# Attention pass: ScalarE evacuates each head's numerator and denominator, with softmax division, hi/lo split and output projection run in groups of heads

A Trainium2 kernel in raw Bass, reviewed for correctness before it was run.

## The reference

~~~python
import numpy as np
import jax
import jax.numpy as jnp
def _softmax(x, axis=-1):
    return jax.nn.softmax(x, axis=axis)
def _gelu(x):
    return jax.nn.gelu(x, approximate=True)
def _silu(x):
    return jax.nn.silu(x)
def _sigmoid(x):
    return jax.nn.sigmoid(x)
def _layernorm(x, axis=-1, eps=1e-05):
    m = jnp.mean(x, axis=axis, keepdims=True)
    v = jnp.var(x, axis=axis, keepdims=True)
    return (x - m) / jnp.sqrt(v + eps)
def _scatter_add(tgt, idx, src, axis=0):
    return tgt.at[idx].add(src)
def _segment_sum(src, seg, n):
    return jax.ops.segment_sum(src, seg, n)
kernel_name = 'mk_decoder_postln_d1_seqx_r4_1e8efe'
def setup_inputs(seed: int=0):
    np.random.seed(seed)
    _w = jnp.asarray
    def _rec_inputs():
        import jax
        import jax.numpy as jnp
        _rk = jax.random.key(seed)
        x = 7.22e-05 + 1 * jax.random.normal(jax.random.fold_in(_rk, 1), (16, 112, 1024), jnp.float32)
        _lenS = 112 - jax.random.randint(jax.random.fold_in(_rk, 7), (16,), 0, max(1, 112 // 4) + 1, jnp.int32)
        _lenS2 = 375 - jax.random.randint(jax.random.fold_in(_rk, 8), (16,), 0, max(1, 375 // 4) + 1, jnp.int32)
        _ctx_4096P = jax.random.normal(jax.random.fold_in(_rk, 11), (16, 16, 1024), jnp.float32)
        _ctx_4096c = jax.random.dirichlet(jax.random.fold_in(_rk, 511), 0.3 * jnp.ones((16,), jnp.float32), (16, 375))
        _ctx_4096t = jnp.einsum('bsk,bkd->bsd', _ctx_4096c, _ctx_4096P)
        _ctx_4096t = _ctx_4096t * jax.lax.rsqrt(jnp.mean(jnp.square(_ctx_4096t)) + 1e-12) * 0.953939
        ctx_4096 = 4.13588e-05 + 0.999923 * (_ctx_4096t + 0.3 * jax.random.normal(jax.random.fold_in(_rk, 611), (16, 375, 1024), jnp.float32))
        return (x, ctx_4096)
    x, ctx_4096 = _rec_inputs()
    def _L0_attn_setup():
        import jax, jax.numpy as jnp
        import numpy as np
        K_FACTOR = 0.5
        key = jax.random.key(seed)
        k1, k2, k3, k4 = jax.random.split(key, 4)
        B, S, H, I = (1, 512, 1024, 2752)
        x = jax.random.normal(k1, (B, S, H), dtype=jnp.float32)
        w_gate = jax.random.normal(k2, (I, H), dtype=jnp.float32) * 0.02
        w_up = jax.random.normal(k3, (I, H), dtype=jnp.float32) * 0.02
        w_down = jax.random.normal(k4, (H, I), dtype=jnp.float32) * 0.02
        return {'x': x, 'w_gate': w_gate, 'w_up': w_up, 'w_down': w_down}
    _L0_attn_all = _L0_attn_setup()
    _L0_attn_in = {k: v for k, v in _L0_attn_all.items() if k in ('w_gate', 'w_up', 'w_down')}
    del _L0_attn_all
    def _L0_xattn_setup():
        import jax, jax.numpy as jnp
        import numpy as np
        DIM = 1024
        NUM_HEADS = 32
        NUM_KV_HEADS = 8
        HEAD_DIM = DIM // NUM_HEADS
        KV_DIM = DIM // (NUM_HEADS // NUM_KV_HEADS)
        B, S = (1, 512)
        key = jax.random.key(seed)
        ks = jax.random.split(key, 7)
        w_scale = DIM ** (-0.5)
        return {'query': jax.random.normal(ks[0], (B, S, DIM), jnp.float32), 'key': jax.random.normal(ks[1], (B, S, DIM), jnp.float32), 'value': jax.random.normal(ks[2], (B, S, DIM), jnp.float32), 'Wq': jax.random.normal(ks[3], (DIM, DIM), jnp.float32) * w_scale, 'Wk': jax.random.normal(ks[4], (DIM, KV_DIM), jnp.float32) * w_scale, 'Wv': jax.random.normal(ks[5], (DIM, KV_DIM), jnp.float32) * w_scale, 'Wo': jax.random.normal(ks[6], (DIM, DIM), jnp.float32) * w_scale}
    _L0_xattn_all = _L0_xattn_setup()
    _L0_xattn_in = {k: v for k, v in _L0_xattn_all.items() if k in ('Wq', 'Wk', 'Wv', 'Wo')}
    del _L0_xattn_all
    def _L0_ffn_setup():
        import jax, jax.numpy as jnp
        import numpy as np
        IN_FEATURES = 1024
        OUT_FEATURES = 1024
        GROUP_SIZE = 128
        PACKED_COLS = IN_FEATURES // 8
        GROUP_COUNT = IN_FEATURES // GROUP_SIZE
        def _dequantize(qweight, qscale, qzeros):
            out_f, packed_cols = qweight.shape
            in_f = packed_cols * 8
            shifts = jnp.arange(0, 32, 4, dtype=jnp.int32)
            w_int = (qweight[:, :, None] >> shifts & 15).reshape(out_f, in_f).astype(jnp.float32)
            w_int = w_int[:, :IN_FEATURES]
            gids = jnp.arange(IN_FEATURES, dtype=jnp.int32) // GROUP_SIZE
            scales = qscale[gids].T
            zeros = qzeros[gids].astype(jnp.float32).T
            return (w_int - zeros) * scales
        key = jax.random.key(seed)
        k1, k2, k3, k4 = jax.random.split(key, 4)
        x = jax.random.normal(k1, (4, 512, IN_FEATURES), dtype=jnp.float32)
        qweight = jax.random.randint(k2, (OUT_FEATURES, PACKED_COLS), jnp.iinfo(jnp.int32).min, jnp.iinfo(jnp.int32).max, dtype=jnp.int32)
        qscale = (jax.random.uniform(k3, (GROUP_COUNT, OUT_FEATURES), dtype=jnp.float32) + 0.5) * 0.01
        qzeros = jax.random.randint(k4, (GROUP_COUNT, OUT_FEATURES), 0, 16, dtype=jnp.int32)
        return {'x': x, 'qweight': qweight, 'qscale': qscale, 'qzeros': qzeros}
    _L0_ffn_all = _L0_ffn_setup()
    _L0_ffn_in = {k: v for k, v in _L0_ffn_all.items() if k in ('qweight', 'qscale', 'qzeros')}
    del _L0_ffn_all
    return {'x': x, 'ctx_4096': ctx_4096, 'L0_attn_w_gate': _L0_attn_in['w_gate'], 'L0_attn_w_up': _L0_attn_in['w_up'], 'L0_attn_w_down': _L0_attn_in['w_down'], 'L0_xattn_Wq': _L0_xattn_in['Wq'], 'L0_xattn_Wk': _L0_xattn_in['Wk'], 'L0_xattn_Wv': _L0_xattn_in['Wv'], 'L0_xattn_Wo': _L0_xattn_in['Wo'], 'L0_ffn_qweight': _L0_ffn_in['qweight'], 'L0_ffn_qscale': _L0_ffn_in['qscale'], 'L0_ffn_qzeros': _L0_ffn_in['qzeros']}
def reference(x, ctx_4096, L0_attn_w_gate, L0_attn_w_up, L0_attn_w_down, L0_xattn_Wq, L0_xattn_Wk, L0_xattn_Wv, L0_xattn_Wo, L0_ffn_qweight, L0_ffn_qscale, L0_ffn_qzeros):
    import jax
    import jax.numpy as jnp
    def _L0_attn_ref(x, w_gate, w_up, w_down):
        import jax, jax.numpy as jnp
        import numpy as np
        K_FACTOR = 0.5
        s = jax.nn.silu(jnp.einsum('bsh,ih->bsi', x, w_gate))
        B, S, I = s.shape
        k = int(K_FACTOR * I)
        _, idx = jax.lax.top_k(-jnp.abs(s), k)
        flat = s.reshape(B * S, I)
        rows = jnp.arange(B * S)[:, None]
        flat = flat.at[rows, idx.reshape(B * S, k)].set(0.0)
        s = flat.reshape(B, S, I)
        s = s * jnp.einsum('bsh,ih->bsi', x, w_up)
        return jnp.einsum('bsi,hi->bsh', s, w_down)
    def _L0_xattn_ref(query, key, value, Wq, Wk, Wv, Wo):
        import jax, jax.numpy as jnp
        import numpy as np
        DIM = 1024
        NUM_HEADS = 32
        NUM_KV_HEADS = 8
        HEAD_DIM = DIM // NUM_HEADS
        KV_DIM = DIM // (NUM_HEADS // NUM_KV_HEADS)
        B, S = (1, 512)
        b, sq, _ = query.shape
        _, sk, _ = key.shape
        rep = NUM_HEADS // NUM_KV_HEADS
        q = (query @ Wq).reshape(b, sq, NUM_HEADS, HEAD_DIM).transpose(0, 2, 1, 3)
        k = (key @ Wk).reshape(b, sk, NUM_KV_HEADS, HEAD_DIM).transpose(0, 2, 1, 3)
        v = (value @ Wv).reshape(b, sk, NUM_KV_HEADS, HEAD_DIM).transpose(0, 2, 1, 3)
        k = jnp.repeat(k, rep, axis=1)
        v = jnp.repeat(v, rep, axis=1)
        scale = HEAD_DIM ** (-0.5)
        scores = jnp.einsum('bhqd,bhkd->bhqk', q, k) * scale
        probs = jax.nn.softmax(scores, axis=-1)
        out = jnp.einsum('bhqk,bhkd->bhqd', probs, v)
        out = out.transpose(0, 2, 1, 3).reshape(b, sq, DIM)
        return out @ Wo
    def _L0_ffn_ref(x, qweight, qscale, qzeros):
        import jax, jax.numpy as jnp
        import numpy as np
        IN_FEATURES = 1024
        OUT_FEATURES = 1024
        GROUP_SIZE = 128
        PACKED_COLS = IN_FEATURES // 8
        GROUP_COUNT = IN_FEATURES // GROUP_SIZE
        def _dequantize(qweight, qscale, qzeros):
            out_f, packed_cols = qweight.shape
            in_f = packed_cols * 8
            shifts = jnp.arange(0, 32, 4, dtype=jnp.int32)
            w_int = (qweight[:, :, None] >> shifts & 15).reshape(out_f, in_f).astype(jnp.float32)
            w_int = w_int[:, :IN_FEATURES]
            gids = jnp.arange(IN_FEATURES, dtype=jnp.int32) // GROUP_SIZE
            scales = qscale[gids].T
            zeros = qzeros[gids].astype(jnp.float32).T
            return (w_int - zeros) * scales
        w = _dequantize(qweight, qscale, qzeros).astype(jnp.bfloat16)
        y = jnp.einsum('bsi,oi->bso', x.astype(jnp.bfloat16), w)
        return y.astype(x.dtype)
    x = _layernorm(x + _L0_attn_ref(x, L0_attn_w_gate, L0_attn_w_up, L0_attn_w_down), axis=-1)
    x = _layernorm(x + _L0_xattn_ref(x, ctx_4096, ctx_4096, L0_xattn_Wq, L0_xattn_Wk, L0_xattn_Wv, L0_xattn_Wo), axis=-1)
    x = _layernorm(x + _L0_ffn_ref(x, L0_ffn_qweight, L0_ffn_qscale, L0_ffn_qzeros), axis=-1)
    return x
_drawn_inputs = setup_inputs
def setup_inputs(seed=0):
    import zlib
    import numpy as np
    out = dict(_drawn_inputs(seed))
    spreads = {}
    factors = {}
    for name, (base, spread) in spreads.items():
        noise = np.random.default_rng([zlib.crc32(name.encode()), seed]).standard_normal(out[name].shape)
        drawn = base * np.exp(spread * noise) if base else spread * noise
        out[name] = jnp.asarray(drawn.astype(out[name].dtype))
    for name, factor in factors.items():
        out[name] = (out[name] * factor).astype(out[name].dtype)
    return out
~~~

## The kernel before

This version passed the check below.

Parts that the change does not touch are left out, as marked.

~~~python
from contextlib import ExitStack
import concourse.bass as bass
from concourse import mybir
F32 = mybir.dt.float32
F32R = mybir.dt.float32r
BF16 = mybir.dt.bfloat16
I32 = mybir.dt.int32
I16 = mybir.dt.int16
ALU = mybir.AluOpType
ACT = mybir.ActivationFunctionType
AX_X = mybir.AxisListType.X
P = 128
B, S, D = 16, 112, 1024
C = 375
CP = C + 1
I = 2752
KD = D // P
MI = (I + P - 1) // P
MI_FULL = I // P
TAIL = I - MI_FULL * P
ZEROED = I // 2
G, GB = 4, 4
T = GB * S
H, KV, HD = 32, 8, 32
REP = H // KV
KT = 3
KN = C // KT
VW = 3 * HD
SCALE = float(HD) ** -0.5
EPS = 1e-5
QG = 128
NQ = D // QG
class Bufs:
    def __init__(self, nc, ctx, tag):
        self.nc, self.ctx, self.tag = nc, ctx, tag
    def sb(self, name, shape, dt):
        return self.ctx.enter_context(self.nc.sbuf_tensor(f"{self.tag}_{name}", shape, dt))
    def ps(self, name, shape, dt):
        return self.ctx.enter_context(self.nc.psum_tensor(f"{self.tag}_{name}", shape, dt))
    def sem(self, name):
        return self.ctx.enter_context(self.nc.semaphore(f"{self.tag}_{name}"))
# ... lines 42 to 45 left out
def dequant_pass(nc, q_weight, q_scale, q_zero, ident_b, w3_dram):
    with ExitStack() as ctx:
# ... lines 48 to 92 left out
        def _(act):
            for k in range(KD):
                act.wait_ge(tr, k + 1)
                nc.scalar.copy(w_io[:, k, :], pt[k % 2][:].rearrange("p o c -> p (o c)")).then_inc(copied, 1)
def context_pass(nc, ctx_t, w_kv, kd, vd):
    KVD = KV * HD
    NB = 5
    with ExitStack() as ctx:
# ... lines 101 to 116 left out
        PAIRS = B // 2
# ... lines 118 to 142 left out
        def _(act):
            act.wait_ge(w_loaded, 16)
            nc.scalar.copy(w_hi[:], w_raw[:]).then_inc(w_hi_done, 1)
            with act.Fori(0, PAIRS) as i:
                for p in range(2):
                    act.wait_ge(loaded[p], 16 * i + 16)
                    act.wait_ge(used, 2 * i + p + 1)
                    nc.scalar.copy(c_hi[p][:], c_raw[p][:]).then_inc(hi_done, 1)
        @block.gpsimd
        def _(pool):
            pool.sem_inc(lo_done, 2)
            for p in range(2):
                nc.gpsimd.memset(c_raw[p][:, :, C:CP], 0.0).then_inc(pads, 1)
                nc.gpsimd.memset(v_out[p][:, :, :, HD:VW], 1.0).then_inc(pads, 1)
            pool.wait_ge(w_hi_done, 1)
            nc.gpsimd.tensor_tensor(w_lo[:], w_raw[:], w_hi[:].bitcast(F32), ALU.subtract).then_inc(w_split, 1)
            with pool.Fori(0, PAIRS) as i:
                for p in range(2):
# ... lines 161 to 164 left out
        def _(pe):
            pe.sem_inc(used, 2)
            pe.wait_ge(w_split, 1)
            with pe.Fori(0, PAIRS) as i:
                for p in range(2):
                    pe.wait_ge(lo_done, 2 * i + p + 3)
                    for j in range(2):
                        pe.wait_ge(evac, NB * (2 * i + p) + j + 1)
                        for k in range(KD):
                            w = slice(j * P, (j + 1) * P)
                            last = matmul3(nc, pk[j][:, 0:CP], w_hi[:, k, w], w_lo[:, k, w],
                                           c_hi[p][:, k, :], c_lo[p][:, k, :], k == 0, k == KD - 1)
                        last.then_inc(proj, 1)
                    for t in range(KT):
                        pe.wait_ge(evac, NB * (2 * i + p) + 3 + t)
                        for k in range(KD):
                            c = slice(t * KN, (t + 1) * KN)
                            last = matmul3(nc, pv[t][0:KN, 0:KVD], c_hi[p][:, k, c], c_lo[p][:, k, c],
                                           w_hi[:, k, KVD:], w_lo[:, k, KVD:], k == 0, k == KD - 1)
                        last.then_inc(proj, 1)
                    pe.drain().then_inc(used, 1)
        @block.vector
        def _(dve):
            dve.sem_inc(evac, NB)
            dve.wait_ge(pads, 4)
            with dve.Fori(0, PAIRS) as i:
                for p in range(2):
                    dve.wait_ge(stored[p], 32 * i + 1)
                    for j in range(2):
                        dve.wait_ge(proj, NB * (2 * i + p) + j + 1)
                        nc.vector.tensor_copy(k_out[p][:, j, 0, :], pk[j][:, 0:CP])
                        dve.drain()
                        nc.vector.tensor_tensor(k_out[p][:, j, 1, :], pk[j][:, 0:CP],
                                                k_out[p][:, j, 0, :].bitcast(F32), ALU.subtract).then_inc(evac, 1)
                    for t in range(KT):
                        dve.wait_ge(proj, NB * (2 * i + p) + 3 + t)
                        nc.vector.tensor_copy(v_out[p][:, t, :, 0:HD],
                                              pv[t][0:KN, 0:KVD].rearrange("p (v d) -> p v d", d=HD)).then_inc(evac, 1)
class Selection:
    AIM = ZEROED + 3.5
    GAINS = (1.0, 1.0, 0.7, 0.5, 0.4, 0.25)
    MEDIAN = 0.7526
    DENSITY = 1903.0
    SAMPLE = 512
# ... lines 209 to 308 left out
def gated_pass(nc, x_t, w_gu, w_d, w_d_tail, ident_f, ident_b, y_dram):
    DC = 3
    N_CH = 2 * MI + KD * DC
    RAW, SPL = 4, 2
    N_EV = 2 * MI + KD
    SPLIT_AT = {KD + 2: 2 * MI + 2, 2 * KD + 2: 2 * MI + 3}
    with ExitStack() as ctx:
# ... lines 316 to 329 left out
        with nc.sbuf_tensor("gp_act", [P, MI, T], F32) as act_t, nc.sbuf_tensor("gp_keys", [S, GB, I], F32) as keys:
            pass
        with nc.sbuf_tensor("gp_h_hi", [P, MI, T], F32R) as h_hi, nc.sbuf_tensor("gp_h_lo", [P, MI, T], F32R) as h_lo:
# ... lines 333 to 343 left out
        block = ctx.enter_context(nc.Block())
        def rows(t):
            return P if t < MI_FULL else TAIL
        def tiles(c):
# ... lines 348 to 353 left out
        def _(sp):
# ... lines 355 to 362 left out
            with sp.Fori(0, G) as g:
                load_x(g)
                for c in range(N_CH):
                    slot, sem = raw[c % RAW], raw_loaded[c % RAW]
                    sp.wait_ge(lo_done, N_CH * g + c + 1)
                    if c < 2 * MI:
                        n = rows(c % MI)
                        sp.dma_start(slot[:, :, 0:n], w_gu[c // MI, :, :, (c % MI) * P:(c % MI) * P + n]
                                     if n < P else w_gu[c // MI, :, :, (c % MI) * P:(c % MI + 1) * P]).then_inc(sem, 16)
                    else:
                        j, cc = divmod(c - 2 * MI, DC)
                        full = [t for t in tiles(cc) if t < MI_FULL]
                        sp.dma_start(slot[:, 0:len(full), :], w_d[j, :, full[0]:full[-1] + 1, :]).then_inc(sem, 16)
                        if cc == DC - 1:
                            sp.dma_start(slot[0:TAIL, len(full), :], w_d_tail[j]).then_inc(sem, 16)
                            if j >= 2:
                                store_y(g, j - 2)
# ... lines 380 to 392 left out
        def _(act):
            act.sem_inc(evac, 2)
            act.sem_inc(keyed, 2)
            with act.Fori(0, G) as g:
                def split_hi(c):
                    act.wait_ge(raw_loaded[c % RAW], sums[c % RAW] * g + upto[c])
                    act.wait_ge(used, N_CH * g + c + 1)
# ... lines 400 to 402 left out
                def make_keys(t):
                    n = rows(t)
                    act.wait_ge(turned, MI * g + t + 1)
                    nc.scalar.activation(keys[:, :, t * P:t * P + n], ptr[t % 2][:, :, 0:n],
                                         ACT.Abs).then_inc(keyed, 1)
                act.wait_ge(x_loaded, 16 * g + 16)
                act.wait_ge(used, N_CH * g + 2)
                for k in range(KD):
                    nc.scalar.copy(x_hi[:, k, :], x_raw[:, k, :]).then_inc(x_hi_done, 1)
                split_hi(0)
                split_hi(1)
# ... lines 414 to 421 left out
                for c in range(MI, 2 * MI):
                    n = rows(c - MI)
                    act.wait_ge(used, N_CH * g + c + 3)
                    act.wait_ge(up_mul, MI * g + c - MI + 1)
                    nc.scalar.copy(up[c % 2][0:n, :], acc[c % 2][0:n, 0:T]).then_inc(evac, 1)
                    split_hi(c + 2)
                for t in range(MI):
                    n = rows(t)
                    act.wait_ge(masked, MI * g + t + 3)
                    nc.scalar.copy(h_hi[0:n, t, :], h[t % 2][0:n, :]).then_inc(h_hi_done, 1)
                    if t in SPLIT_AT:
                        split_hi(SPLIT_AT[t])
                for j in range(KD):
# ... lines 435 to 439 left out
                    act.wait_ge(y_stored[j % 2], 16 * (KD // 2) * g + 16 * (j // 2) + 1)
                    nc.scalar.copy(y[j % 2][:], acc[j % 2][:, 0:T]).then_inc(evac, 1)
        @block.gpsimd
        def _(pool):
# ... lines 444 to 446 left out
            pool.sem_inc(h_lo_done, 2)
            nc.gpsimd.memset(act_t[TAIL:P, MI - 1, :], 0.0).then_inc(pads, 1)
            pool.wait_ge(pads, 1)
            nc.gpsimd.memset(keep[:, :, I:], 0.0).then_inc(pads, 1)
            pool.wait_ge(pads, 2)
            with pool.Fori(0, G) as g:
# ... lines 453 to 463 left out
                for c in range(2 * MI):
                    split_lo(c + 2)
                    if c >= MI:
                        t, n = c - MI, rows(c - MI)
                        pool.wait_ge(evac, N_EV * g + c + 3)
                        nc.gpsimd.tensor_tensor(act_t[0:n, t, :], act_t[0:n, t, :], up[c % 2][0:n, :],
                                                ALU.mult).then_inc(up_mul, 1)
                for t in range(MI):
                    n = rows(t)
# ... lines 473 to 480 left out
        def _(dve):
# ... lines 482 to 484 left out
            with dve.Fori(0, G) as g:
# ... lines 486 to 490 left out
                for t in range(MI):
                    n = rows(t)
                    dve.wait_ge(masks, MI * g + t + 1)
                    dve.wait_ge(up_mul, MI * g + t + 3)
                    dve.wait_ge(h_lo_done, MI * g + t + 1)
                    nc.vector.tensor_tensor(h[t % 2][0:n, :], act_t[0:n, t, :],
                                            pmk[t % 2][0:n].rearrange("p b s -> p (b s)"),
                                            ALU.mult).then_inc(masked, 1)
        @block.tensor
        def _(pe):
            pe.sem_inc(used, SPL)
            pe.wait_ge(pads, 2)
            with pe.Fori(0, G) as g:
                def turn(t):
                    pe.wait_ge(evac, N_EV * g + t + 3)
                    pe.wait_ge(keyed, MI * g + t + 1)
                    for b in range(GB):
                        last = nc.tensor.transpose(ptr[t % 2][:, b, :], act_t[:, t, b * S:(b + 1) * S], ident_f[:])
                    last.then_inc(turned, 1)
                def turn_mask(t):
                    pe.wait_ge(masked, MI * g + t + 1)
# ... lines 512 to 516 left out
                for c in range(2 * MI):
                    n = rows(c % MI)
                    pe.wait_ge(lo_done, N_CH * g + c + RAW + 1)
                    pe.wait_ge(evac, N_EV * g + c + 1)
# ... lines 521 to 529 left out
                for j in range(KD):
                    pe.wait_ge(evac, N_EV * g + 2 * MI + j + 1)
                    for cc in range(DC):
                        c = 2 * MI + DC * j + cc
                        pe.wait_ge(lo_done, N_CH * g + c + RAW + 1)
                        for t in tiles(cc):
                            n, s = rows(t), t - KD * cc
                            if j == 0:
                                if t + 2 < MI:
# ... lines 539 to 543 left out
def layer_norm(nc, dve, src, stats, mv, var_eps, rstd, dst, ready, rooted, value):
# ... lines 545 to 550 left out
    dve.wait_ge(rooted, value)
    return nc.vector.tensor_scalar(dst, src, mv[:, 0:1], rstd[:, 0:1], ALU.subtract, ALU.mult)
def query_pass(nc, x_tok, y_dram, w_q, ident_f, y1_dram, qd):
    with ExitStack() as ctx:
# ... lines 555 to 572 left out
        names = ("w_loaded", "w_hi_done", "w_split", "loaded", "tok", "added", "ready", "rooted", "normed",
                 "turned", "t_hi", "t_lo", "proj", "q_hi", "q_lo", "y1_stored", "half")
        (w_loaded, w_hi_done, w_split, loaded, tok, added, ready, rooted, normed,
         turned, t_hi, t_lo, proj, q_hi, q_lo, y1_stored, half) = (m.sem(n) for n in names)
        q_stored = [m.sem(f"q_stored{i}") for i in range(2)]
        block = ctx.enter_context(nc.Block())
        @block.sync
        def _(sp):
            for s in (y1_stored, *q_stored):
                sp.sem_inc(s, 1)
            sp.dma_start(wq_raw[:], w_q).then_inc(w_loaded, 16)
            with sp.Fori(0, G) as g:
# ... lines 585 to 596 left out
            for s in q_stored:
                sp.wait_ge(s, 16 * G * KV + 1)
        @block.gpsimd
        def _(pool):
            nc.gpsimd.memset(neg_half[:], -0.5).then_inc(half, 1)
            pool.wait_ge(w_hi_done, 1)
            nc.gpsimd.tensor_tensor(wq_lo[:], wq_raw[:], wq_hi[:].bitcast(F32), ALU.subtract).then_inc(w_split, 1)
            pool.wait_ge(half, 1)
            with pool.Fori(0, B) as n:
                pool.wait_ge(ready, n + 1)
                nc.gpsimd.tensor_tensor(rstd[:], var_eps[:], neg_half[:], ALU.pow).then_inc(rooted, 1)
        @block.scalar
        def _(act):
            act.wait_ge(w_loaded, 16)
            nc.scalar.copy(wq_hi[:], wq_raw[:]).then_inc(w_hi_done, 1)
            with act.Fori(0, G) as g:
                for b in range(GB):
                    for i in range(2):
                        act.wait_ge(turned, 2 * GB * g + 2 * b + i + 1)
                        if b == 0 and i == 0:
                            act.wait_ge(proj, KV * g + 1)
                        nc.scalar.copy(y1_hi[:, 4 * i:4 * i + 4, b * S:(b + 1) * S],
                                       p_turn[i][:, :, 0:S]).then_inc(t_hi, 1)
                for j in range(KV):
                    act.wait_ge(proj, KV * g + j + 2)
                    act.wait_ge(q_stored[j % 2], 16 * KV * g + 32 * (j // 2) + 1)
                    nc.scalar.copy(q_out[j % 2][:, 0, :], p_q[j % 2][:, 0:T]).then_inc(q_hi, 1)
        @block.vector
        def _(dve):
            dve.sem_inc(t_lo, 2)
            dve.sem_inc(q_lo, 2)
            dve.sem_inc(added, 1)
            with dve.Fori(0, G) as g:
                def lo_part(b):
# ... lines 631 to 650 left out
        def _(pe):
            pe.sem_inc(proj, 1)
            pe.wait_ge(w_split, 1)
            with pe.Fori(0, G) as g:
# ... lines 655 to 662 left out
                for b in range(GB):
# ... lines 664 to 666 left out
                    for i in range(2):
                        pe.wait_ge(t_lo, 2 * GB * g + 2 * b + i + 1)
                        for k in range(4):
                            kk = 4 * i + k
                            last = nc.tensor.transpose(p_turn[i][:, k, 0:S], y1[:, b, kk * P:(kk + 1) * P],
                                                       ident_f[0:S, 0:S])
                        last.then_inc(turned, 1)
                pe.wait_ge(t_lo, 2 * GB * g + 2 * GB + 2)
                for j in range(KV):
                    pe.wait_ge(q_lo, KV * g + j + 1)
                    for k in range(KD):
                        w = slice(j * P, (j + 1) * P)
                        last = matmul3(nc, p_q[j % 2][:, 0:T], wq_hi[:, k, w], wq_lo[:, k, w],
                                       y1_hi[:, k, :], y1_lo[:, k, :], k == 0, k == KD - 1)
                    last.then_inc(proj, 1)
def attention_pass(nc, kd, vd, qd, y1_dram, w_o, w3_dram, ident_f, out):
    STACK = 3 * HD
    KR = STACK + 2
    with ExitStack() as ctx:
        m = Bufs(nc, ctx, "ap")
        qs = [m.sb(f"qs{i}", [KR, REP, KV, S], F32R) for i in range(2)]
        ks = [m.sb(f"ks{i}", [KR, 2, 4, CP], F32R) for i in range(2)]
        vs = [m.sb(f"vs{i}", [KN, KT, KV, VW], F32) for i in range(2)]
        y1 = [m.sb(f"y1{i}", [S, D], F32) for i in range(2)]
        probs = [m.sb(f"probs{i}", [KN, KT, T], F32) for i in range(2)]
        wo_raw = [m.sb(f"wo_raw{i}", [P, D], F32) for i in range(2)]
        wo_hi = m.sb("wo_hi", [P, KD, D], F32R)
        wo_lo = m.sb("wo_lo", [P, KD, D], F32R)
        w3 = m.sb("w3", [P, KD, D], BF16)
        n_max = m.sb("n_max", [S, H], F32)
        nm_hi = m.sb("nm_hi", [H, S], F32R)
        nm_lo = m.sb("nm_lo", [H, S], F32R)
        recip = m.sb("recip", [HD, T], F32)
        o_t = m.sb("o_t", [P, KD, S], F32)
        o_hi = m.sb("o_hi", [P, KD, S], F32R)
        o_lo = m.sb("o_lo", [P, KD, S], F32R)
        y2 = m.sb("y2", [S, D], F32)
        y2_t = m.sb("y2_t", [P, KD, S], BF16)
        lin = m.sb("lin", [S, D], BF16)
        fin = m.sb("fin", [S, D], F32)
        stats = m.sb("stats", [S, 2, 6], F32)
        mv = m.sb("mv", [S, 2], F32)
        var_eps = m.sb("var_eps", [S, 1], F32)
        rstd = m.sb("rstd", [S, 1], F32)
        neg_half = m.sb("neg_half", [S, 1], F32)
        p_s = [m.ps(f"p_s{i}", [S, 512], F32) for i in range(2)]
        p_t = [m.ps(f"p_t{i}", [P, 512], F32) for i in range(2)]
        p_o = m.ps("p_o", [P, 512], F32)
        p_turn = m.ps("p_turn", [P, 512], F32)
        p_y = m.ps("p_y", [S, D], F32)
        names = ("w_loaded", "ones", "half", "scored", "maxed", "nm_turned", "nmh", "nml", "t_scored", "exped",
                 "pv", "normed_o", "o_hi_done", "turned", "turn_read", "proj", "y2_done", "lin_mm", "lin_done",
                 "ready", "rooted", "o_lo_done", "fin_done", "wo_hi_done", "wo_lo_done")
        (w_loaded, ones, half, scored, maxed, nm_turned, nmh, nml, t_scored, exped,
         pv, normed_o, o_hi_done, turned, turn_read, proj, y2_done, lin_mm, lin_done,
         ready, rooted, o_lo_done, fin_done, wo_hi_done, wo_lo_done) = (m.sem(n) for n in names)
        loaded = [m.sem(f"loaded{i}") for i in range(2)]
        wo_loaded = [m.sem(f"wo_loaded{i}") for i in range(2)]
        nm_put = m.sem("nm_put")
        stored = m.sem("stored")
        block = ctx.enter_context(nc.Block())
        N_LOAD = 3 + 6 + 1 + 1
        AHEAD = (0, 0, 4, 5, 5, 6, 6, 6)
        BEHIND = 1
        def ahead(h):
            return range(sum(AHEAD[:h]), sum(AHEAD[:h + 1]))
        def turns(eng, turn):
            turn(0, 0, True, False)
            with eng.Fori(0, B // 2 - 1) as i:
                turn(2 * i + 1, 1, True, True)
                turn(2 * i + 2, 0, True, True)
            turn(B - 1, 1, False, True)
        @block.sync
        def _(sp):
            def load(n, p):
                sp.wait_ge(pv, KV * n - KV + 2)
                sp.wait_ge(y2_done, n)
                fetch(n, p)
            def fetch(n, p):
                for part, s in enumerate((0, 0, 1)):
                    sp.dma_start(qs[p][part * HD:(part + 1) * HD].bitcast(F32).rearrange("d j m q -> d j (m q)"),
                                 qd[n, s]).then_inc(loaded[p], 16)
                for part, s in enumerate((0, 1, 0)):
                    for mk in range(2):
                        sp.dma_start(ks[p][part * HD:(part + 1) * HD, mk].bitcast(F32),
                                     kd[n, mk, s]).then_inc(loaded[p], 16)
                sp.dma_start(vs[p][:].rearrange("p t v w -> p (t v w)"), vd[n]).then_inc(loaded[p], 16)
# ... lines 754 to 760 left out
            def store(n):
                sp.wait_ge(fin_done, n + 1)
                sp.dma_start(out[n], fin[:]).then_inc(stored, 16)
            def turn(n, p, next_, last_):
                if next_:
                    load(n + 1, 1 - p)
                if last_:
                    store(n - 1)
                if next_:
                    put_max(n + 1, 1 - p)
            sp.sem_inc(nm_put, 1)
            sp.sem_inc(stored, 1)
            fetch(0, 0)
            sp.dma_start(w3[:], w3_dram).then_inc(w_loaded, 16)
# ... lines 775 to 781 left out
            sp.wait_ge(stored, 16 * B + 1)
        @block.gpsimd
        def _(pool):
            nc.gpsimd.memset(neg_half[:], -0.5).then_inc(half, 1)
            pool.wait_ge(half, 1)
            for p in range(2):
                nc.gpsimd.memset(ks[p][STACK:KR].bitcast(F32), 1.0).then_inc(ones, 1)
            pool.wait_ge(ones, 2)
            for k in range(KD):
                pool.wait_ge(wo_hi_done, k + 1)
                nc.gpsimd.tensor_tensor(wo_lo[:, k, :], wo_raw[k % 2][:], wo_hi[:, k, :].bitcast(F32),
                                        ALU.subtract).then_inc(wo_lo_done, 1)
            pool.wait_ge(wo_lo_done, KD)
            def root(x):
                pool.wait_ge(ready, x + 1)
                nc.gpsimd.tensor_tensor(rstd[:], var_eps[:], neg_half[:], ALU.pow).then_inc(rooted, 1)
            def turn(n, p, next_, last_):
                for h in range(KV):
                    if last_ and h == BEHIND + 1:
                        root(2 * n - 1)
                        pool.wait_ge(rooted, 2 * n)
                    pool.wait_ge(o_hi_done, KV * n + h + 1)
                    nc.gpsimd.tensor_tensor(o_lo[:, h, :], o_t[:, h, :], o_hi[:, h, :].bitcast(F32),
                                            ALU.subtract).then_inc(o_lo_done, 1)
                pool.wait_ge(o_lo_done, KV * n + KV + 1)
                root(2 * n)
                pool.wait_ge(rooted, 2 * n + 1)
            pool.sem_inc(o_lo_done, 1)
            turns(pool, turn)
            root(2 * B - 1)
        @block.scalar
        def _(act):
            def max_hi(n):
                act.wait_ge(nm_turned, n + 1)
                if not isinstance(n, int) or n > 0:
                    act.wait_ge(nm_put, 32 * n + 1)
                nc.scalar.activation(nm_hi[:], p_turn[0:H, 0:S], ACT.Copy, scale=-1.0).then_inc(nmh, 1)
            def evacuate(dst, count):
                for i in range(2):
                    act.wait_ge(turned, count + i + 1)
                    nc.scalar.copy(dst[:, 4 * i:4 * i + 4, :],
                                   p_turn[:].rearrange("p (k s) -> p k s", k=4)[:, :, 0:S]).then_inc(turn_read, 1)
            def split_hi(n, h):
                act.wait_ge(normed_o, KV * n + h + 3)
                nc.scalar.copy(o_hi[:, h, :], o_t[:, h, :]).then_inc(o_hi_done, 1)
            def behind(n):
                evacuate(y2_t, 2 * n)
                act.wait_ge(lin_mm, n + 1)
                nc.scalar.copy(lin[:], p_y[:]).then_inc(lin_done, 1)
            def turn(n, p, next_, last_):
                for h in range(KV):
                    for t in range(KT):
                        x = h * KT + t
                        act.wait_ge(t_scored, KV * KT * n + x + 1)
                        if t == 0:
                            act.wait_ge(pv, KV * n + h + 1)
                        nc.scalar.activation(probs[h % 2][:, t, :], p_t[x % 2][0:KN, 0:T], ACT.Exp,
                                             scale=SCALE).then_inc(exped, 1)
                    if last_ and h == BEHIND:
                        behind(n - 1)
                    if h == 2:
                        act.wait_ge(proj, n + 1)
                    if h >= 2:
                        split_hi(n, h - 2)
                if next_:
                    max_hi(n + 1)
                split_hi(n, KV - 2)
                split_hi(n, KV - 1)
            act.sem_inc(turn_read, 1)
            act.sem_inc(exped, 2)
            act.sem_inc(lin_done, 1)
            for k in range(KD):
                act.wait_ge(wo_loaded[k % 2], 16 * (k // 2 + 1))
                nc.scalar.copy(wo_hi[:, k, :], wo_raw[k % 2][:]).then_inc(wo_hi_done, 1)
            max_hi(0)
            turns(act, turn)
            behind(B - 1)
        @block.vector
        def _(dve):
            def maxima(n, xs):
                for x in xs:
                    h, j = divmod(x, REP)
                    dve.wait_ge(scored, H * n + x + 1)
                    nc.vector.reduce_max(n_max[:, j * KV + h:j * KV + h + 1], p_s[x % 2][:, 0:C],
                                         AX_X).then_inc(maxed, 1)
            def max_lo(n):
                dve.wait_ge(nmh, n + 1)
                nc.vector.scalar_tensor_tensor(out=nm_lo[:], in0=p_turn[0:H, 0:S], scalar=-1.0,
                                               in1=nm_hi[:].bitcast(F32), op0=ALU.mult,
                                               op1=ALU.subtract).then_inc(nml, 1)
            def divide(n, h):
                dve.wait_ge(pv, KV * n + h + 3)
                dve.wait_ge(o_lo_done, KV * n - KV + h + 2 if not isinstance(n, int) or n else 1)
                nc.vector.reciprocal(recip[:], p_o[HD:2 * HD, 0:T])
                dve.drain()
                for j in range(REP):
                    q = slice(j * S, (j + 1) * S)
                    last = nc.vector.tensor_tensor(o_t[j * HD:(j + 1) * HD, h, :], p_o[0:HD, q], recip[:, q], ALU.mult)
                last.then_inc(normed_o, 1)
            def behind(n):
                dve.wait_ge(lin_done, n + 2)
                dve.wait_ge(stored, 16 * n + 1)
                nc.vector.tensor_tensor(fin[:], lin[:], y2[:], ALU.add)
                dve.drain()
                layer_norm(nc, dve, fin[:], stats, mv, var_eps, rstd, fin[:], ready, rooted,
                           2 * n + 2).then_inc(fin_done, 1)
            def turn(n, p, next_, last_):
                for h in range(KV):
                    if next_:
                        maxima(n + 1, ahead(h))
                    if h >= 1:
                        divide(n, h - 1)
                    if last_ and h == BEHIND + 1:
                        behind(n - 1)
                if next_:
                    max_lo(n + 1)
                divide(n, KV - 1)
                dve.wait_ge(proj, n + 2)
                nc.vector.tensor_tensor(y2[:], p_y[:], y1[p][:], ALU.add)
                dve.drain()
                layer_norm(nc, dve, y2[:], stats, mv, var_eps, rstd, y2[:], ready, rooted,
                           2 * n + 1).then_inc(y2_done, 1)
            dve.sem_inc(maxed, 2)
            dve.sem_inc(normed_o, 2)
            dve.sem_inc(y2_done, 1)
            maxima(0, range(H))
            max_lo(0)
            turns(dve, turn)
            behind(B - 1)
        @block.tensor
        def _(pe):
            def first_scores(n, p, xs, most):
                for _, x in zip(range(most), xs):
                    h, j = divmod(x, REP)
                    pe.wait_ge(maxed, H * n + x + 1)
                    nc.tensor.matmul(p_s[x % 2][:, 0:CP], qs[p][0:STACK, j, h, :],
                                     ks[p][0:STACK, h // 4, h % 4, :], start=True, stop=True).then_inc(scored, 1)
            def turn_maxima(n, reads):
                pe.wait_ge(maxed, H * n + H + 2)
                pe.wait_ge(turn_read, reads + 1)
                nc.tensor.transpose(p_turn[0:H, 0:S], n_max[:], ident_f[0:S, 0:S]).then_inc(nm_turned, 1)
            def second_scores(n, p, h, between):
                for t in range(KT):
                    x = h * KT + t
                    pe.wait_ge(exped, KV * KT * n + x + 1)
                    nc.tensor.matmul(p_t[x % 2][0:KN, 0:T], ks[p][0:KR, h // 4, h % 4, t * KN:(t + 1) * KN],
                                     qs[p][:, :, h, :], start=True, stop=True).then_inc(t_scored, 1)
                    between()
            def values(n, p, h, between):
                pe.wait_ge(exped, KV * KT * n + KT * h + KT + 2)
                pe.wait_ge(normed_o, KV * n + h + 2)
                for t in range(KT):
                    last = nc.tensor.matmul(p_o[0:VW, 0:T], vs[p][:, t, h, :], probs[h % 2][:, t, :],
                                            start=(t == 0), stop=(t == KT - 1))
                    if t == KT - 1:
                        last.then_inc(pv, 1)
                    between()
            def turn_both(src, count):
                for i in range(2):
                    pe.wait_ge(turn_read, count + i + 1)
                    for k in range(4):
                        kk = 4 * i + k
                        last = nc.tensor.transpose(p_turn[:, k * P:k * P + S], src[:, kk * P:(kk + 1) * P],
                                                   ident_f[0:S, 0:S])
                    last.then_inc(turned, 1)
                pe.wait_ge(turn_read, count + 3)
            def linear():
                for c in range(2):
                    cols = slice(c * 512, (c + 1) * 512)
                    for k in range(KD):
                        last = nc.tensor.matmul(p_y[:, cols], y2_t[:, k, :], w3[:, k, cols],
                                                start=(k == 0), stop=(k == KD - 1))
                last.then_inc(lin_mm, 1)
            def behind(n):
                pe.wait_ge(y2_done, n + 2)
                pe.wait_ge(nml, n + 2 if not isinstance(n, int) or n < B - 1 else B)
                turn_both(y2, 2 * n)
                linear()
            def turn(n, p, next_, last_):
                pe.wait_ge(nm_put, 32 * n + 33)
                for h in range(KV):
                    xs = iter(ahead(h) if next_ else ())
                    if next_ and sum(AHEAD[:h]) == 0 < AHEAD[h]:
                        await_load(n + 1, 1 - p)
                    def between():
                        first_scores(n + 1, 1 - p, xs, 1)
                    second_scores(n, p, h, between)
                    if h >= 1:
                        values(n, p, h - 1, between)
                    if last_ and h == BEHIND:
                        behind(n - 1)
                if next_:
                    turn_maxima(n + 1, 2 * n)
                values(n, p, KV - 1, lambda: None)
                pe.wait_ge(lin_done, n + 1)
                for c in range(2):
                    cols = slice(c * 512, (c + 1) * 512)
                    for k in range(KD):
                        if c == 0:
                            pe.wait_ge(o_lo_done, KV * n + k + 2)
                        last = matmul3(nc, p_y[:, cols], o_hi[:, k, :], o_lo[:, k, :], wo_hi[:, k, cols],
                                       wo_lo[:, k, cols], k == 0, k == KD - 1)
                last.then_inc(proj, 1)
            def await_load(n, p):
                if isinstance(n, int):
                    pe.wait_ge(loaded[p], 16 * N_LOAD * (n // 2 + 1))
                else:
                    pe.wait_ge(loaded[p], 8 * N_LOAD * (n + 2 - p))
            pe.sem_inc(pv, 2)
            pe.sem_inc(proj, 1)
            pe.wait_ge(ones, 2)
            await_load(0, 0)
            first_scores(0, 0, iter(range(H)), H)
            turn_maxima(0, 0)
            pe.wait_ge(w_loaded, 16)
            pe.wait_ge(wo_lo_done, KD)
            turns(pe, turn)
            behind(B - 1)
def make_identities(nc, ident_f, ident_b):
    with ExitStack() as ctx:
        zeroed = ctx.enter_context(nc.semaphore("id_zeroed"))
        made = ctx.enter_context(nc.semaphore("id_made"))
        block = ctx.enter_context(nc.Block())
        @block.gpsimd
        def _(pool):
            nc.gpsimd.memset(ident_f[:], 0.0).then_inc(zeroed, 1)
            pool.wait_ge(zeroed, 1)
            nc.gpsimd.affine_select(out=ident_f[:], in_=ident_f[:], compare_op=ALU.not_equal, fill=1.0, base=0,
                                    pattern=[[-1, P]], channel_multiplier=1).then_inc(made, 1)
            pool.wait_ge(made, 1)
            nc.gpsimd.tensor_copy(ident_b[:], ident_f[:]).then_inc(made, 1)
def build(nc, a, out):
    kd = nc.dram_tensor("k_scratch", (B, P, 2 * 2 * CP), F32, kind="Internal").ap()
    vd = nc.dram_tensor("v_scratch", (B, KN, KT * KV * VW), F32, kind="Internal").ap()
    qd = nc.dram_tensor("q_scratch", (G, GB, 2, P, KV, S), F32, kind="Internal").ap()
    yd = nc.dram_tensor("y_scratch", (G, KD, P, T), F32, kind="Internal").ap()
    y1d = nc.dram_tensor("y1_scratch", (B, S, D), F32, kind="Internal").ap()
    w3d = nc.dram_tensor("w3_scratch", (P, KD, D), BF16, kind="Internal").ap()
    with ExitStack() as ctx:
        ident_f = ctx.enter_context(nc.sbuf_tensor("ident_f", [P, P], F32))
        ident_b = ctx.enter_context(nc.sbuf_tensor("ident_b", [P, P], BF16))
# ... lines 1023 to 1026 left out
        query_pass(nc, a["x_tok"], yd, a["w_q"], ident_f, y1d, qd)
        k_v = kd.rearrange("b (v d) (m s c) -> b m s d v c", d=HD, m=2, s=2)
        q_v = qd.rearrange("g b s (j d) m q -> (g b) s d j (m q)", d=HD)
        attention_pass(nc, k_v, vd, q_v, y1d, a["w_o"], w3d, ident_f, out)
def kernel(x, ctx_4096, L0_attn_w_gate, L0_attn_w_up, L0_attn_w_down, L0_xattn_Wq, L0_xattn_Wk, L0_xattn_Wv,
# ... lines 1032 to 1058 left out
    aps = {n: nc.dram_tensor(f"in_{n}", v.shape, mybir.dt.from_np(v.dtype), kind="ExternalInput").ap()
           for n, v in arrays.items()}
    out = nc.dram_tensor("out_0", (B, S, D), F32, kind="ExternalOutput").ap()
# ... lines 1062 to 1065 left out
~~~

## The change

The single PSUM bank `p_o` was held until VectorE had taken a reciprocal of 32 partitions and done four multiplies for every head. ScalarE now copies numerator and denominator into stacked SBUF buffers `o_num` and `o_den`, so TensorE can start the next head's values as soon as the copy ends. Heads are handled in groups of three, three and two: one reciprocal covers up to 96 partitions, and the hi copy, the lo subtraction and the projection's waits go per group. The buffers alternate between two copies, and `o_taken` becomes the handshake between ScalarE, TensorE and VectorE.

~~~diff
--- before.py
+++ after.py
@@ -695,9 +695,10 @@
         w3 = m.sb("w3", [P, KD, D], BF16)
         n_max = m.sb("n_max", [S, H], F32)
         nm_hi = m.sb("nm_hi", [H, S], F32R)
         nm_lo = m.sb("nm_lo", [H, S], F32R)
-        recip = m.sb("recip", [HD, T], F32)
+        o_num = [m.sb(f"o_num{i}", [P, T], F32) for i in range(2)]
+        o_den = [m.sb(f"o_den{i}", [P, T], F32) for i in range(2)]
         o_t = m.sb("o_t", [P, KD, S], F32)
         o_hi = m.sb("o_hi", [P, KD, S], F32R)
         o_lo = m.sb("o_lo", [P, KD, S], F32R)
         y2 = m.sb("y2", [S, D], F32)
@@ -714,12 +715,12 @@
         p_o = m.ps("p_o", [P, 512], F32)
         p_turn = m.ps("p_turn", [P, 512], F32)
         p_y = m.ps("p_y", [S, D], F32)
         names = ("w_loaded", "ones", "half", "scored", "maxed", "nm_turned", "nmh", "nml", "t_scored", "exped",
-                 "pv", "normed_o", "o_hi_done", "turned", "turn_read", "proj", "y2_done", "lin_mm", "lin_done",
+                 "pv", "o_taken", "normed_o", "o_hi_done", "turned", "turn_read", "proj", "y2_done", "lin_mm", "lin_done",
                  "ready", "rooted", "o_lo_done", "fin_done", "wo_hi_done", "wo_lo_done")
         (w_loaded, ones, half, scored, maxed, nm_turned, nmh, nml, t_scored, exped,
-         pv, normed_o, o_hi_done, turned, turn_read, proj, y2_done, lin_mm, lin_done,
+         pv, o_taken, normed_o, o_hi_done, turned, turn_read, proj, y2_done, lin_mm, lin_done,
          ready, rooted, o_lo_done, fin_done, wo_hi_done, wo_lo_done) = (m.sem(n) for n in names)
         loaded = [m.sem(f"loaded{i}") for i in range(2)]
         wo_loaded = [m.sem(f"wo_loaded{i}") for i in range(2)]
         nm_put = m.sem("nm_put")
@@ -727,8 +728,11 @@
         block = ctx.enter_context(nc.Block())
         N_LOAD = 3 + 6 + 1 + 1
         AHEAD = (0, 0, 4, 5, 5, 6, 6, 6)
         BEHIND = 1
+        GROUPS = ((0, 1, 2), (3, 4, 5), (6, 7))
+        NG = len(GROUPS)
+        GROUP_OF = {h: g for g, heads in enumerate(GROUPS) for h in heads}
         def ahead(h):
             return range(sum(AHEAD[:h]), sum(AHEAD[:h + 1]))
         def turns(eng, turn):
             turn(0, 0, True, False)
@@ -795,19 +799,20 @@
             def root(x):
                 pool.wait_ge(ready, x + 1)
                 nc.gpsimd.tensor_tensor(rstd[:], var_eps[:], neg_half[:], ALU.pow).then_inc(rooted, 1)
             def turn(n, p, next_, last_):
-                for h in range(KV):
-                    if last_ and h == BEHIND + 1:
+                for g in range(NG):
+                    if last_ and g == 0:
                         root(2 * n - 1)
                         pool.wait_ge(rooted, 2 * n)
-                    pool.wait_ge(o_hi_done, KV * n + h + 1)
-                    nc.gpsimd.tensor_tensor(o_lo[:, h, :], o_t[:, h, :], o_hi[:, h, :].bitcast(F32),
+                    heads = slice(GROUPS[g][0], GROUPS[g][-1] + 1)
+                    pool.wait_ge(o_hi_done, NG * n + g + 1)
+                    nc.gpsimd.tensor_tensor(o_lo[:, heads, :], o_t[:, heads, :], o_hi[:, heads, :].bitcast(F32),
                                             ALU.subtract).then_inc(o_lo_done, 1)
-                pool.wait_ge(o_lo_done, KV * n + KV + 1)
+                pool.wait_ge(o_lo_done, NG * n + NG + NG)
                 root(2 * n)
                 pool.wait_ge(rooted, 2 * n + 1)
-            pool.sem_inc(o_lo_done, 1)
+            pool.sem_inc(o_lo_done, NG)
             turns(pool, turn)
             root(2 * B - 1)
         @block.scalar
         def _(act):
@@ -820,11 +825,22 @@
                 for i in range(2):
                     act.wait_ge(turned, count + i + 1)
                     nc.scalar.copy(dst[:, 4 * i:4 * i + 4, :],
                                    p_turn[:].rearrange("p (k s) -> p k s", k=4)[:, :, 0:S]).then_inc(turn_read, 1)
-            def split_hi(n, h):
-                act.wait_ge(normed_o, KV * n + h + 3)
-                nc.scalar.copy(o_hi[:, h, :], o_t[:, h, :]).then_inc(o_hi_done, 1)
+            def take(n, p, h):
+                g = GROUP_OF[h]
+                buf, rows = (p * NG + g) % 2, slice((h - GROUPS[g][0]) * HD, (h - GROUPS[g][0] + 1) * HD)
+                act.wait_ge(pv, KV * n + h + 3)
+                if h == GROUPS[g][0]:
+                    act.wait_ge(normed_o, NG * n + g - 2 + 1 + NG)
+                nc.scalar.copy(o_num[buf][rows, :], p_o[0:HD, 0:T])
+                nc.scalar.copy(o_den[buf][rows, :], p_o[HD:2 * HD, 0:T]).then_inc(o_taken, 1)
+            def split_hi(n, g):
+                heads = slice(GROUPS[g][0], GROUPS[g][-1] + 1)
+                act.wait_ge(normed_o, NG * n + g + 1 + NG)
+                if g == 0:
+                    act.wait_ge(proj, n + 1)
+                nc.scalar.copy(o_hi[:, heads, :], o_t[:, heads, :]).then_inc(o_hi_done, 1)
             def behind(n):
                 evacuate(y2_t, 2 * n)
                 act.wait_ge(lin_mm, n + 1)
                 nc.scalar.copy(lin[:], p_y[:]).then_inc(lin_done, 1)
@@ -836,20 +852,21 @@
                         if t == 0:
                             act.wait_ge(pv, KV * n + h + 1)
                         nc.scalar.activation(probs[h % 2][:, t, :], p_t[x % 2][0:KN, 0:T], ACT.Exp,
                                              scale=SCALE).then_inc(exped, 1)
+                    if h >= 1:
+                        take(n, p, h - 1)
                     if last_ and h == BEHIND:
                         behind(n - 1)
-                    if h == 2:
-                        act.wait_ge(proj, n + 1)
-                    if h >= 2:
-                        split_hi(n, h - 2)
+                    if h >= 2 and h - 2 == GROUPS[GROUP_OF[h - 2]][-1]:
+                        split_hi(n, GROUP_OF[h - 2])
                 if next_:
                     max_hi(n + 1)
-                split_hi(n, KV - 2)
-                split_hi(n, KV - 1)
+                take(n, p, KV - 1)
+                split_hi(n, NG - 1)
             act.sem_inc(turn_read, 1)
             act.sem_inc(exped, 2)
+            act.sem_inc(o_taken, 1)
             act.sem_inc(lin_done, 1)
             for k in range(KD):
                 act.wait_ge(wo_loaded[k % 2], 16 * (k // 2 + 1))
                 nc.scalar.copy(wo_hi[:, k, :], wo_raw[k % 2][:]).then_inc(wo_hi_done, 1)
@@ -868,16 +885,20 @@
                 dve.wait_ge(nmh, n + 1)
                 nc.vector.scalar_tensor_tensor(out=nm_lo[:], in0=p_turn[0:H, 0:S], scalar=-1.0,
                                                in1=nm_hi[:].bitcast(F32), op0=ALU.mult,
                                                op1=ALU.subtract).then_inc(nml, 1)
-            def divide(n, h):
-                dve.wait_ge(pv, KV * n + h + 3)
-                dve.wait_ge(o_lo_done, KV * n - KV + h + 2 if not isinstance(n, int) or n else 1)
-                nc.vector.reciprocal(recip[:], p_o[HD:2 * HD, 0:T])
+            def divide(n, p, g):
+                buf, rows = (p * NG + g) % 2, len(GROUPS[g]) * HD
+                dve.wait_ge(o_taken, KV * n + GROUPS[g][-1] + 2)
+                dve.wait_ge(o_lo_done, NG * n + g + 1)
+                nc.vector.reciprocal(o_den[buf][0:rows, :], o_den[buf][0:rows, :])
                 dve.drain()
-                for j in range(REP):
-                    q = slice(j * S, (j + 1) * S)
-                    last = nc.vector.tensor_tensor(o_t[j * HD:(j + 1) * HD, h, :], p_o[0:HD, q], recip[:, q], ALU.mult)
+                for r, h in enumerate(GROUPS[g]):
+                    for j in range(REP):
+                        q = slice(j * S, (j + 1) * S)
+                        last = nc.vector.tensor_tensor(o_t[j * HD:(j + 1) * HD, h, :],
+                                                       o_num[buf][r * HD:(r + 1) * HD, q],
+                                                       o_den[buf][r * HD:(r + 1) * HD, q], ALU.mult)
                 last.then_inc(normed_o, 1)
             def behind(n):
                 dve.wait_ge(lin_done, n + 2)
                 dve.wait_ge(stored, 16 * n + 1)
@@ -888,22 +909,22 @@
             def turn(n, p, next_, last_):
                 for h in range(KV):
                     if next_:
                         maxima(n + 1, ahead(h))
-                    if h >= 1:
-                        divide(n, h - 1)
+                    if h >= 1 and h - 1 == GROUPS[GROUP_OF[h - 1]][-1]:
+                        divide(n, p, GROUP_OF[h - 1])
                     if last_ and h == BEHIND + 1:
                         behind(n - 1)
                 if next_:
                     max_lo(n + 1)
-                divide(n, KV - 1)
+                divide(n, p, NG - 1)
                 dve.wait_ge(proj, n + 2)
                 nc.vector.tensor_tensor(y2[:], p_y[:], y1[p][:], ALU.add)
                 dve.drain()
                 layer_norm(nc, dve, y2[:], stats, mv, var_eps, rstd, y2[:], ready, rooted,
                            2 * n + 1).then_inc(y2_done, 1)
             dve.sem_inc(maxed, 2)
-            dve.sem_inc(normed_o, 2)
+            dve.sem_inc(normed_o, NG)
             dve.sem_inc(y2_done, 1)
             maxima(0, range(H))
             max_lo(0)
             turns(dve, turn)
@@ -928,9 +949,9 @@
                                      qs[p][:, :, h, :], start=True, stop=True).then_inc(t_scored, 1)
                     between()
             def values(n, p, h, between):
                 pe.wait_ge(exped, KV * KT * n + KT * h + KT + 2)
-                pe.wait_ge(normed_o, KV * n + h + 2)
+                pe.wait_ge(o_taken, KV * n + h + 1)
                 for t in range(KT):
                     last = nc.tensor.matmul(p_o[0:VW, 0:T], vs[p][:, t, h, :], probs[h % 2][:, t, :],
                                             start=(t == 0), stop=(t == KT - 1))
                     if t == KT - 1:
@@ -973,15 +994,15 @@
                 if next_:
                     turn_maxima(n + 1, 2 * n)
                 values(n, p, KV - 1, lambda: None)
                 pe.wait_ge(lin_done, n + 1)
-                for c in range(2):
-                    cols = slice(c * 512, (c + 1) * 512)
-                    for k in range(KD):
-                        if c == 0:
-                            pe.wait_ge(o_lo_done, KV * n + k + 2)
-                        last = matmul3(nc, p_y[:, cols], o_hi[:, k, :], o_lo[:, k, :], wo_hi[:, k, cols],
-                                       wo_lo[:, k, cols], k == 0, k == KD - 1)
+                for g, heads in enumerate(GROUPS):
+                    pe.wait_ge(o_lo_done, NG * n + g + 1 + NG)
+                    for c in range(2):
+                        cols = slice(c * 512, (c + 1) * 512)
+                        for k in heads:
+                            last = matmul3(nc, p_y[:, cols], o_hi[:, k, :], o_lo[:, k, :], wo_hi[:, k, cols],
+                                           wo_lo[:, k, cols], k == 0, k == KD - 1)
                 last.then_inc(proj, 1)
             def await_load(n, p):
                 if isinstance(n, int):
                     pe.wait_ge(loaded[p], 16 * N_LOAD * (n // 2 + 1))
~~~

## The check

The check is the build for the chip, then a run in the instruction-level simulator with its race detector on. The run must end, and the outputs must be finite and agree with the reference within bounds. The ways it can end:

A. it passes
B. a data race: two accesses to the same memory (SBUF, PSUM or DRAM) that nothing orders, a PSUM bank conflict among them
C. a semaphore race: a wait that different increments can meet, or an increment or clear that is not ordered with a wait and can change what the wait sees
D. deadlock or hang: instructions wait on each other for ever, whether the build finds the cycle, the simulator stops, or the run times out
E. NaN or inf turns up in an output or on the way
F. wrong values: finite, but they differ from the reference by more than the check allows
G. a read of memory that was never written or still holds another tile's data, or an access out of bounds
H. the build refuses the kernel: no space, an operand or instruction that the hardware rules do not allow, or a check of the builder such as low-precision accumulation
I. the chip stops the program with an error

## The review, before the run

**`p_o` (PE writes, ACT reads).** `pv` starts at 2, so it is 8n+h+3 after `values(n,h)`; `take` waits for exactly that. `o_taken` starts at 1, so it is 8n+h+2 after `take(n,h)`. `values(n,h)` waits for 8n+h+1, which is `take(n,h-1)`. Only the second copy of a take increments. ACT is strict FIFO, and the passing version already let the last of several DVE multiplies release `p_o`. VectorE no longer touches this bank.

**`o_num`/`o_den`.** `(p * NG + g) % 2` equals the parity of m = 3n+g, because p = n mod 2, so group m shares its buffer with m-2. `normed_o` starts at 3 and is m+4 after divide m. The first take of group m waits for m+2, which is divide m-2. For n=0 the waits are 2, 3 and 4; the initial 3 meets the first two, and divide(0,0) meets the third. `divide` waits for `KV * n + GROUPS[g][-1] + 2`, the group's last take. The reciprocal covers 96 or 64 rows, all written by then. The in-place reciprocal is drained before the multiplies.

**`o_t`, `o_hi`, `o_lo`.** `o_lo_done` starts at 3 and is 3n+g+4 after the Pool op. `divide` waits for 3n+g+1, the same group one trip earlier. PE waits for 3n+g+4, and Pool's closing wait is 3n+6. `split_hi` waits for 3n+g+4 on `normed_o`. Group 0 also waits for `proj` at n+1, so PE has finished reading the previous trip. Pool inherits that order through `o_hi_done`.

**Deadlock.**
- ACT runs exp(h), then take(h-1); PE runs second scores(h), then values(h-1). values(h-1) needs take(h-2), which precedes exp(h) on ACT.
- take(6) needs divide(n,0), which DVE issues at h=3 once take(2) is done.
- split_hi(0) at h=4 and split_hi(1) at h=7 each follow the take that their divide needs.
- The first scores that DVE's maxima consume before each divide are issued by PE in the same or an earlier head.
- Pool's `root(2 * n - 1)` now comes first in a turn. DVE's `behind(n-1)` at h=2 feeds it and needs no Pool output of turn n except that root.
- At the end of a turn, max_hi precedes take(7), max_lo precedes divide(2), and neither waits on the other's successor.
- The first and last turns close too.

**Orders once implied by per-head divides.** Reuse of `lin` is covered: ACT waits for a divide that follows DVE's read of `lin`. `n_max`, `nm_lo`, `p_turn`, `y2`, `probs` and the loads keep explicit waits.

**PSUM projection.** The two column halves now have accumulation groups open together. `p_y` is 4 KiB per partition, so each half is one bank. The Trainium skill's PSUM page limits a `first_mm` clear to the output's bank, so neither disturbs the other. The order of k within each half is unchanged. `lin_done` still guards the start.

**Operands.** ACT moves 32 rows between starts 0/32 and 0/32/64, all quadrant aligned; DVE made similar moves before. Both multiply inputs start at `r * HD`, so they share a quadrant.

**SBUF space, the least trusted place.** Bytes per partition:
- qs 28672, ks 24064, vs 18432, y1 8192, probs 10752
- wo_raw 8192, wo_hi and wo_lo 65536, w3 16384
- n_max and nm 1024, new buffers 7168, `o_t`/`o_hi`/`o_lo` 10752
- y2, y2_t, lin and fin 12032

That is 211200, plus 768 for the identities and up to 320 for small tiles at 64-byte padding: about 212290. The Trainium skill's SBUF page gives about 208 KiB usable, or 212992. It fits with roughly 700 bytes to spare, unless hidden allocations are larger than expected.

**Numerics.** The copies are fp32, and the reciprocal and multiply are unchanged. Denominators are sums of exponentials after max subtraction, so they stay near or above 1.

Chances: A 86%, B 4%, C 1%, D 2%, E 1%, F 1%, G 1%, H 4%, I 0%.

Forecast: A.

## The result

The version passed the check.

## An earlier try

An earlier version of this change deadlocked:

~~~text
DeadlockException: Deadlock detected!
simulate(): machine quiescent with 11 timeline(s) still parked — deadlock:
  core 0 I-6028: parked on SemWait { wait: SyncWait { sync_type: semaphore, id: 174, ant_name: Some("ap_o_hi_done"), wait_mode: sem_ge_reg, wait_value: None, wait_reg: Some("Pool_tmp_6025") }, receive_overhead_ns: 35 }
  core 0 I-6030: parked on DeviceAcquire { device: Engine { engine: Pool, component: WAIT_STAGE }, role: OTHER, parts: DeviceParts { mask: 65535, mode: 0 } }
  core 0 I-6312: parked on SemWait { wait: SyncWait { sync_type: semaphore, id: 171, ant_name: Some("ap_pv"), wait_mode: sem_ge_reg, wait_value: None, wait_reg: Some("Activation_tmp_6309") }, receive_overhead_ns: 8 }
  core 0 I-6313: parked on DeviceAcquire { device: Engine { engine: Activation, component: WAIT_STAGE }, role: OTHER, parts: DeviceParts { mask: 65535, mode: 0 } }
  core 0 I-6315: parked on DeviceAcquire { device: Engine { engine: Activation, component: WAIT_STAGE }, role: OTHER, parts: DeviceParts { mask: 65535, mode: 0 } }
[cut]
~~~

From that version to this one:

~~~diff
--- before.py
+++ after.py
@@ -795,19 +795,19 @@
                 pool.wait_ge(wo_hi_done, k + 1)
                 nc.gpsimd.tensor_tensor(wo_lo[:, k, :], wo_raw[k % 2][:], wo_hi[:, k, :].bitcast(F32),
                                         ALU.subtract).then_inc(wo_lo_done, 1)
             pool.wait_ge(wo_lo_done, KD)
             def root(x):
                 pool.wait_ge(ready, x + 1)
                 nc.gpsimd.tensor_tensor(rstd[:], var_eps[:], neg_half[:], ALU.pow).then_inc(rooted, 1)
             def turn(n, p, next_, last_):
                 for g in range(NG):
-                    if last_ and g == 1:
+                    if last_ and g == 0:
                         root(2 * n - 1)
                         pool.wait_ge(rooted, 2 * n)
                     heads = slice(GROUPS[g][0], GROUPS[g][-1] + 1)
                     pool.wait_ge(o_hi_done, NG * n + g + 1)
                     nc.gpsimd.tensor_tensor(o_lo[:, heads, :], o_t[:, heads, :], o_hi[:, heads, :].bitcast(F32),
                                             ALU.subtract).then_inc(o_lo_done, 1)
                 pool.wait_ge(o_lo_done, NG * n + NG + NG)
                 root(2 * n)
                 pool.wait_ge(rooted, 2 * n + 1)
~~~

## Which parts matter

Each of these was run through the same check:

- the change without its part at lines 824 to 852 (from `def split_hi(n, h):`) of the kernel before: deadlocked ("DeadlockException: Deadlock detected! / simulate(): machine quiescent with 29 timeline(s) still parked — deadlock: /   core 0 I-5839: parked on SemWait { wait: SyncWait { sync_type: semaphore, id: 168, ant_name: Some("ap_nml"), wait_mode: sem_ge_imm, wait_value: Some(2), wait_reg: None }, receive_overhead_ns: 0 }")

## Why

**Place of `root(2 * n - 1)` on Pool.** Here two runs that differ in one condition decide. The earlier try deadlocked with `if last_ and g == 1:`. The shown version has `if last_ and g == 0:`, that condition is the only difference printed, and it passes.

Code order in a turn with `last_` true (the first is n=1):
- DVE issues `behind(n - 1)` at h=2, before `maxima` for `ahead(3)` and before `divide(n, p, 0)`, both at h=3. Inside `behind`, `layer_norm` stops at `dve.wait_ge(rooted, value)` with value 2n, which only `root(2 * n - 1)` raises.
- ACT issues `split_hi(n, 0)` at h=4, after `take(n, p, 2)` at h=3.
- Pool, in the earlier try, first waited on `o_hi_done` for group 0 and only then issued that root.

The chain follows. DVE, held at `rooted`, has done maxima x=0..3 of n+1. That gives `maxed` 2+32(n+1)+4, which allows first scores up to x=5. PE, in h=3, needs x=6 in the `between()` after its third second-score matmul, so it never reaches `values(n, p, 2)`. ACT waits at `take(n, p, 2)` on `pv` and never reaches `split_hi(n, 0)`. Pool waits on `o_hi_done` ahead of the root that DVE wants.

The printed log shows Pool on `ap_o_hi_done` and ACT on `ap_pv`, which fits. It is cut before any DVE or PE line, so that part of the chain is read from the code. Without the PE stall the cycle would still close, since `split_hi(n, 0)` needs `divide(n, p, 0)`.

The old kernel could root after two lo parts, because DVE then issued divides 0 and 1 before `behind`. Grouping moved the first divide behind it.

**Hand-over of `p_o`.** `take` waits for `KV * n + h + 3` on `pv`. `values` waits for `KV * n + h + 1` on `o_taken`, which starts at 1, so it waits for the take of the head before.

The run without the change's part at lines 824 to 852 has no take and no starting increment. PE then stops at `values(0, 0)` in h=1. The scores of `ahead(2)` are not issued, and DVE stops in `maxima` before `max_lo(1)`. The printed wait on `ap_nml` for 2 fits. This shows that the part is needed; it does not test the exact counts.

**Stacked buffers.** Group m=3n+g uses buffer m mod 2. Its first take waits for `normed_o` at m+2, which is divide m-2. Because NG is odd, the buffer index needs the `p * NG` term to keep alternating from one turn to the next; `g % 2` alone would put group 2 of one turn and group 0 of the next in one buffer (not run).

**Reuse of `o_t`, `o_hi`, `o_lo`.** `divide` waits for the lo part of the same group one turn earlier. `split_hi` of group 0 waits on `proj`. PE waits for `NG * n + g + 1 + NG`. Leaving out the final NG there would let PE read the previous turn's lo part (not run).

**Multiply inputs.** Both start at row `r * HD`. The Trainium skill's VectorE page says that the compiler back end refuses a `tensor_tensor` whose two SBUF inputs start on different partitions. Different row offsets for numerator and denominator would therefore be a fault (not run).

**Projection.** Two accumulation groups are now open at once. The seven PSUM tensors take 2+2+1+1+2 = 8 banks, and each half of `p_y` fills one, so the first matmul of one half does not clear the other.

The evidence gives no margin for SBUF space and no error figure; it says only that both were within what the check allows.

## On a chip

Only the second of the two copies in `take` raises `o_taken`, so a chip must have the first copy's writes landed by then. The code assumes this from ScalarE's in-order queue, but nothing shown measures the order in which two ScalarE writes become visible to other engines.

## The review in hindsight

The forecast was right. The step that decided it was: "Pool's `root(2 * n - 1)` now comes first in a turn. DVE's `behind(n-1)` at h=2 feeds it and needs no Pool output of turn n except that root." The earlier try, with that root one group later, deadlocked, so this was the right line to check.

The counts for `o_taken`, `normed_o` and `o_lo_done` agree with the code, and so do the buffer parity and the bank argument for `p_y`.

One real weakness is the weighting. The review gave least trust to SBUF space, while the position of the root was closed in two sentences. It gave `divide(n,0)` at h=3 and `behind(n-1)` at h=2 in separate points, but did not put them together to say why the root must stand before group 0 and not merely early. The pass confirms that the buffers fit, but not the stated 700 bytes to spare.

## What to carry to other kernels

When per-item work is batched into groups, the first result of a group comes later in its engine's program than the first item did. Look again at every other job slotted into that sequence on all engines: a job placed "after item 2" may now stand behind a wait that cannot be met until that job is done. Write the code order of each engine side by side and follow every wait to its increment, as the one-condition difference between the deadlocked try and the passing version shows.
